# A change to a kernel

A Trainium2 kernel in raw Bass. Each change is traced through the code before it is run; then its result is given, and at the end why.

## The inputs

The reference program's inputs, by name, type and shape:

~~~text
L0_attn_x: float32 [8, 512, 128]
L0_attn_ln1_w: float32 [128]
L0_attn_Wq: float32 [128, 128]
L0_attn_Wk: float32 [128, 128]
L0_attn_Wv: float32 [128, 128]
L0_attn_rel_bias: float32 [32, 16]
L0_attn_scale: float32 [16]
L0_attn_Wo: float32 [128, 128]
L0_attn_ln2_w: float32 [128]
L0_attn_W1: float32 [128, 512]
L0_attn_W2: float32 [512, 128]
L0_ffn_router_w: float32 [8, 128]
L0_ffn_gate_w: float32 [8, 352, 128]
L0_ffn_up_w: float32 [8, 352, 128]
L0_ffn_down_w: float32 [8, 128, 352]
~~~

## The kernel

This version passes the check below. Parts that the changes do not touch are left out, as marked.

~~~python
from contextlib import ExitStack
import numpy as np
import concourse.bass as bass
from concourse import mybir
ALU = mybir.AluOpType
ACT = mybir.ActivationFunctionType
AX = mybir.AxisListType.X
F32 = mybir.dt.float32
BF16 = mybir.dt.bfloat16
I32 = mybir.dt.int32
P = 128
NEG = -1.0e30
RING = 8
COPIES = 16
ROWS = 72
UNITS = 5
GROUPS = 4
NU = UNITS * GROUPS
LN_EPS = 1e-5
RMS_EPS = 1e-6
KQ_EPS = 1e-6
NO_ROW = 1 << 20
# ... lines 23 to 32 stand in the diff
EARLY = 16
EARLY_AT = 15
M1_USES = ("rx", "logits", "vsum", "o0", "o1", "yt", "wo", "zt", "h0", "h1", "h2", "h3", "ffn", "count")
ROUTE_USES = ("rx", "logits", "count")
def bucket_starts(buckets, max_distance):
    exact = buckets // 2
    d = np.arange(1, 4 * max_distance)
    big = exact + (np.log((d / exact).astype(np.float32)) / np.float32(np.log(max_distance / exact))
                   * (buckets - exact)).astype(np.int32)
    of = np.where(d < exact, d, np.minimum(big, buckets - 1))
    return [int(d[np.argmax(of >= r)]) for r in range(exact, buckets)]
def block_kernel(nc, x_d, ln1_d, wq_d, wk_d, wv_d, rel_d, scale_d, wo_d, ln2_d, w1_d, w2_d,
                 router_d, gate_d, up_d, down_d, out_d):
    NB, S, D = x_d.shape
    BUCKETS, H = rel_d.shape
    DH = D // H
    HID = w1_d.shape[1]
    E, I, _ = gate_d.shape
    T = S // P
    NT = NB * T
    NTOK = NB * S
    HC = HID // P
    IC = [(c * P, min(P, I - c * P)) for c in range((I + P - 1) // P)]
# ... lines 56 to 68 left out
    with ExitStack() as ctx:
        def sb(name, shape, dt=F32):
            return ctx.enter_context(nc.sbuf_tensor(name, shape, dt))
        def sem(name):
            return ctx.enter_context(nc.semaphore(name))
        X = sb("X", [P, NT, D])
        XA = sb("XA", [P, T, D])
# ... lines 76 to 86 left out
        assert 2 * E * I <= 8192
        WQKV = sb("WQKV", [P, 3 * D])
        WO = sb("WO", [P, D])
        W1 = sb("W1", [P, HID])
        W2 = sb("W2", [P, HC, D])
        RT = sb("RT", [P, E])
        LNW = sb("LNW", [P, 2])
        SCB = sb("SCB", [P, H])
        IDN = sb("IDN", [P, P])
        NIB = sb("NIB", [P, P], BF16)
        TRI = sb("TRI", [P, P])
        ONES = sb("ONES", [P, P])
        ST = sb("ST", [P, NT, 6])
# ... lines 100 to 105 stand in the diff
        XAR = sb("XAR", [P, T, D])
        XART = sb("XART", [P, S])
        XSUM = sb("XSUM", [P, NB])
        QK = sb("QK", [P, T, 2 * D])
        SQ = sb("SQ", [P, T, 2 * D])
        SS = sb("SS", [P, T * 2 * H])
        RSQ = sb("RSQ", [P, T * 2 * H])
        PF = sb("PF", [P, 2, S])
        PP = sb("PP", [P, 2, 3, S], BF16)
        OS = sb("OS", [P, 2, S])
        RD = sb("RD", [P, T, H])
        YN = sb("YN", [P, T, D])
        YT = sb("YT", [P, S])
        Y = sb("Y", [P, T, D])
        YJ = sb("YJ", [P, T, D])
        VROW = sb("VROW", [1, D])
        ZT = sb("ZT", [P, S])
        H1T = sb("H1T", [P, HC, S])
        A = sb("A", [P, T, D])
        STP = sb("STP", [P, 2, T, 6])
        MVP = sb("MVP", [P, 2, T, 2])
# ... lines 127 to 132 stand in the diff
        LG = sb("LG", [P, T, E])
        LG2 = sb("LG2", [P, T, E])
        OH = sb("OH", [P, 2, T, E])
        EQ = sb("EQ", [P, T, E])
        REV = sb("REV", [P, T, E])
        MX = sb("MX", [P, 4, T])
        EX = sb("EX", [P, T, E + 1])
        MM = sb("MM", [P, T, E])
        TB = sb("TB", [P, T + 1, E])
        POS = sb("POS", [P, T, E])
        PSEL = sb("PSEL", [P, 2, T, E])
        POSF = sb("POSF", [P, 2, T])
        IDX = [sb(f"IDX{r}", [P, 2, T], I32) for r in range(2)]
# ... lines 146 to 155 left out
        BR, CMR, RB = rows[:, 0:3 * P], rows[:, 3 * P:4 * P], rows[:, 4 * P:4 * P + BUCKETS]
# ... lines 157 to 167 left out
        SGB = [PF[:, r, 0:NIC * P] for r in range(2)]
        HTB = [QK[:, 2 * r:2 * r + 2, :].rearrange("p a b -> p (a b)")[:, 0:NIC * P] for r in range(2)]
        YS = [sb(f"YS{r}", [P, D])[:, :] for r in range(RING)]
        SC = ctx.enter_context(nc.psum_tensor("SC", [P, 2, 1024], F32))
        OA = ctx.enter_context(nc.psum_tensor("OA", [P, 2, 512], F32))
        M0 = ctx.enter_context(nc.psum_tensor("M0", [P, 512], F32))
        M1 = ctx.enter_context(nc.psum_tensor("M1", [P, 512], F32))
        x_in = [sem(f"x_in{i}") for i in range(4)]
        w_in = sem("w_in")
        rel_in = sem("rel_in")
        w2_in = sem("w2_in")
        const_rdy = sem("const_rdy")
        wq_rdy = sem("wq_rdy")
        bias_rows = sem("bias_rows")
        bias_dram = sem("bias_dram")
        bias_in = sem("bias_in")
        tab_raw = sem("tab_raw")
# ... lines 185 to 190 stand in the diff
        xar_rdy = sem("xar_rdy")
        m0_full, m0_free = sem("m0_full"), sem("m0_free")
        rest_full = sem("rest_full")
        nib_rdy = sem("nib_rdy")
        m1_full, m1_free = sem("m1_full"), sem("m1_free")
        v2f_rdy = sem("v2f_rdy")
        ss_rdy = sem("ss_rdy")
        rs_rdy = sem("rs_rdy")
        seed_rdy = sem("seed_rdy")
        qk_norm = sem("qk_norm")
        part1_rdy = sem("part1_rdy")
        part2_rdy = sem("part2_rdy")
        parts_out = sem("parts_out")
        kq_in = [sem("kq_in0"), sem("kq_in1")]
        qk_done = sem("qk_done")
        exp_done = sem("exp_done")
        mul_dve, mul_pool = sem("mul_dve"), sem("mul_pool")
        pv_done = sem("pv_done")
        o_out = sem("o_out")
        yn_rdy = sem("yn_rdy")
        ssy_rdy = sem("ssy_rdy")
# ... lines 212 to 217 stand in the diff
        xb2_rdy = sem("xb2_rdy")
        route_d = sem("route_d")
        route_e = sem("route_e")
        route_m = sem("route_m")
        route_w = sem("route_w")
        idx_rdy = sem("idx_rdy")
        dest_rdy = sem("dest_rdy")
        scattered = [sem("scattered0"), sem("scattered1")]
        dummy_out = sem("dummy_out")
        pad_rdy = sem("pad_rdy")
        pad_out = sem("pad_out")
        table_rdy = sem("table_rdy")
# ... lines 230 to 246 left out
        HX = NT // 4
        USES0 = 6
# ... lines 249 to 253 left out
        def drained(body, k):
            return use1(body, k) + 1
        def due(v, b, n):
            c, r = divmod(NU * b + n - v, NU)
            return c + 1 if r == 0 else -1
# ... lines 259 to 280 left out
        def copy_lot(copy, i, lot):
            todo = [(dst, SC[0:k, i % 2, P * j + c0:P * j + c0 + n])
                    for j, blk in enumerate(lot) for k, c0, n, at in pieces(*blk)
                    for dst in [WALL[0:k, at:at + n]]]
            for j, (dst, src) in enumerate(todo):
                ins = copy(dst, src)
            ins.then_inc(wt_free[i % 2], 1)
        def mul_first(eng, g, u):
            e = EB[u].rearrange("p (j c) -> p j c", j=2)
            h0 = col(g, 2 * u)
            tab = TAB[:, h0:h0 + 3:2, :].rearrange("p j (a c) -> p j a c", a=3)[:, :, 0:3:2, :]
            v = e[:, :, 0:256].rearrange("p j (a c) -> p j a c", a=2)
            return eng.tensor_tensor(v, v, tab, ALU.mult)
        def mul_mid(eng, g, u):
            e = EB[2 + u].rearrange("p (j c) -> p j c", j=2)
            h0 = col(g, 2 * u)
            a, z = e[:, :, 0:256], e[:, :, 384:512]
            return [eng.tensor_tensor(a, a, TAB[:, h0:h0 + 3:2, P:3 * P], ALU.mult),
                    eng.tensor_tensor(z, z, TAB[:, h0:h0 + 3:2, P:2 * P], ALU.mult)]
        def store(sp, b):
            sp.wait_ge(f_out[b % 2], b // 2 + 1)
            sp.dma_start(out_v[:, T * b:T * (b + 1), :], X[:, T * b:T * (b + 1), :]).then_inc(out_done[b % 2], 16)
# ... lines 303 to 308 left out
        def weights_offset(eng, s):
            at = slice(s, s + 1) if isinstance(s, int) else bass.ds(s, 1)
            return eng.value_load(SRI[0:1, 1, at], min_val=0, max_val=(E - 1) * WEXP)
        @block.sync
        def _(sp):
            def load_x(i):
                sp.dma_start(X[:, HX * i:HX * (i + 1), :], x_v[:, HX * i:HX * (i + 1), :]).then_inc(x_in[i], 16)
# ... lines 316 to 341 left out
            def stack(b):
                r = b % 2
                for m in range(2):
                    sp.wait_ge(m0_free, USES0 * b + 5 + m)
                    sp.dma_start(parts_d.ap()[r, m].rearrange("c p t -> p c t"), PP[:, m, :, :]).then_inc(parts_out, 16)
                sp.wait_ge(parts_out, 32 * (b + 1))
                for half in range(2):
                    hs = slice(8 * half, 8 * half + 8)
                    if b > 0:
                        sp.wait_ge(qk_done, NU * (b - 1) + NU // 2 * (half + 1))
                    at = 2 * r * 3 * P * S + 8 * half * S
                    for c in range(3):
                        sp.dma_start(KS[24 * c:24 * c + 24, hs, :],
                                     bass.AP(parts_d, at + 3 * P * S, [[H * S, DH], [P * S, 3], [1, 8 * S]])
                                     ).then_inc(kq_in[half], 16)
                        sp.dma_start(QS[24 * c:24 * c + 24, hs, :],
                                     bass.AP(parts_d, at + c * P * S, [[H * S, DH], [0, 3], [1, 8 * S]])
# ... lines 359 to 369 left out
            def load(s, r, it):
                at = slice(s, s + 1) if isinstance(s, int) else bass.ds(s, 1)
                row = sp.value_load(SRI[0:1, 0, at], min_val=0, max_val=DUMMY)
# ... lines 373 to 376 left out
            for r in range(2):
                sp.wait_ge(scattered[r], 16 * (NT - (2 * T if r == (NB - 1) % 2 else 0)))
# ... lines 379 to 385 left out
            for r in range(2):
                sp.wait_ge(scattered[r], 16 * NT)
# ... lines 388 to 403 left out
        def _(pe):
            def take0(b, k):
                if USES0 * b + k > 0:
                    pe.wait_ge(m0_free, USES0 * b + k)
            def take1(body, k):
                if use1(body, k) > 0:
                    pe.wait_ge(m1_free, use1(body, k))
            def turn4(bank, src):
                for t in range(T):
                    mm = pe.transpose(bank[:, P * t:P * (t + 1)], src[:, t, :], IDN[:, :])
                return mm
            def pre_xt(b):
                take0(b, 0)
                pe.wait_ge(xar_rdy, b + 1)
                turn4(M0, XAR).then_inc(m0_full, 1)
            def pre_qk(b, i):
# ... lines 420 to 425 left out
                mm.then_inc(m0_full, 1)
            def pre_val(b):
# ... lines 428 to 430 left out
                mm.then_inc(m0_full, 1)
            def pre_turn(b, m):
# ... lines 433 to 437 left out
                mm.then_inc(m0_full, 1)
# ... lines 439 to 466 left out
            def pv(b, g, vals, t, q0, n, probs, first=False, last=False):
                for j in range(4):
                    h = col(g, j)
                    mm = pe.matmul(OA[32 * j:32 * j + 32, g // 2, q0:q0 + n], vals[:, t, 32 * h:32 * h + 32], probs(j),
                                   start=first, stop=last, skip_group_check=True)
                return mm
            def pv01(b, g):
                pe.wait_ge(mul_dve, 16 * b + 4 * g + 1)
                pe.wait_ge(mul_pool, 12 * b + 3 * g + 1)
                pe.wait_ge(m0_free, USES0 * b + 4)
# ... lines 477 to 489 left out
            def pv4(b, g):
                pe.wait_ge(mul_dve, 16 * b + 4 * g + 4)
                e = lambda j: EB[4][:, 256 * j:256 * j + 256]
                pv(b, g, V2[b % 2], 2, 256, 256, e, last=g % 2 == 1).then_inc(pv_done, 1)
            def ffn(body, tiles):
                take1(body, "ffn")
                pe.wait_ge(m1_free, drained(body, "h3"))
# ... lines 497 to 501 left out
            def on_m1(body, k):
                b = body - 2 if k in ROUTE_USES else body - 1
                take1(body, k)
                if k in ("o0", "o1"):
# ... lines 506 to 511 left out
                elif k == "vsum":
                    mm = pe.matmul(M1[0:1, 0:P], XSUM[:, b:b + 1], WQKV[:, 2 * D:3 * D], start=True, stop=True)
                elif k == "yt":
                    pe.wait_ge(yn_rdy, b + 1)
                    mm = turn4(M1, YN)
                elif k == "wo":
                    pe.wait_ge(m1_free, drained(body, "yt"))
# ... lines 519 to 522 left out
                elif k == "zt":
                    pe.wait_ge(m1_free, drained(body, "wo"))
                    mm = turn4(M1, Y)
                elif k in ("h0", "h1", "h2", "h3"):
                    c = int(k[1])
                    pe.wait_ge(m1_free, drained(body, "zt"))
# ... lines 529 to 531 left out
                elif k == "ffn":
                    mm = ffn(body, range(T // 2, T))
                elif k == "rx":
                    pe.wait_ge(xb_rdy, b + 1)
                    for t in range(T):
                        mm = pe.transpose(M1[:, P * t:P * (t + 1)], XB[b % 2][:, t, 0, 0:D], IDN[:, :])
                elif k == "logits":
                    pe.wait_ge(m1_free, drained(body, "rx"))
# ... lines 540 to 547 left out
            def weights(n, lot):
# ... lines 549 to 552 left out
                for i, (kind, a, c) in enumerate(lot):
                    dst = SC[:, n % 2, P * i:P * (i + 1)]
                    pe.wait_ge(stg_in[2 if kind == "d" else a], 16)
                    if kind == "gu":
                        mm = pe.transpose(dst, (WG_N, WU_N)[a][:, c, :], IDN[:, :])
                    else:
                        i0, k = IC[c]
                        mm = pe.transpose(dst[0:k, :], WD_N[:, a, i0:i0 + k], IDN[:, :])
                mm.then_inc(wt_full, 1)
            def xt(s, r, nload):
# ... lines 563 to 565 left out
            def gu(s, r):
# ... lines 567 to 569 left out
                for m in range(2):
                    for c, (i0, n) in enumerate(IC):
                        mm = pe.matmul(SC[0:n, r % 2, 512 * m + P * c:512 * m + P * (c + 1)], WSEL[r % 2][:, I * m + i0:I * m + i0 + n],
                                       XGT[r % 2], start=True, stop=True)
                mm.then_inc(gu_full, 1)
            def down(s, r, off):
# ... lines 576 to 578 left out
                for c, (i0, n) in enumerate(IC):
# ... lines 580 to 584 left out
            def step(s, r, it):
                if not isinstance(s, int) or s + 1 not in (EARLY, STILES, STILES + 1):
                    xt(s + 1, r + 1, 16 * (it + 1 + (r + 1) // RING))
# ... lines 588 to 591 left out
            def early(s):
                if s == 0:
                    pe.wait_ge(table_rdy, 1)
                    pe.wait_ge(m0_free, USES0 * NB)
# ... lines 596 to 613 left out
            PRE = PE_AT[0]
            for b in range(NB + 2):
                at = PE_AT[b >= NB]
                for n in range(NU):
# ... lines 618 to 628 left out
                    if 1 <= due(PRE["val"], b, n) < NB:
                        pre_val(due(PRE["val"], b, n))
                    for m in range(2):
                        if 1 <= due(PRE[f"turn{m}"], b, n) < NB:
                            pre_turn(due(PRE[f"turn{m}"], b, n), m)
                        for k in range(2):
                            if 1 <= due(PRE[f"peel{m}{k}"], b, n) < NB:
                                peel(due(PRE[f"peel{m}{k}"], b, n), m, k)
                    if 2 <= due(PRE["xt"], b, n) < NB:
                        pre_xt(due(PRE["xt"], b, n))
                    for i in range(2):
                        if 2 <= due(PRE[f"qk{i}"], b, n) < NB:
                            pre_qk(due(PRE[f"qk{i}"], b, n), i)
                    for k in uses(b):
                        if k == "ffn" and n == at["ffn_a"]:
                            ffn(b, range(T // 2))
                        if n == at[k]:
# ... lines 646 to 651 left out
            xt(EARLY, 0, 16 * (EARLY // RING + 1))
# ... lines 653 to 658 left out
        def _(act):
            def exp_unit(b, n):
                u = n % UNITS
                act.wait_ge(qk_done, NU * b + n + 1)
                done = 3 * (GROUPS * b + n // UNITS) + (-2, -2, -1, -1, 0)[u]
                if done > 0:
                    act.wait_ge(pv_done, done)
                act.activation(EB[u], SC[:, n % 2, :], ACT.Exp).then_inc(exp_done, 1)
            def pre_copy(b, k):
                act.wait_ge(m0_full, USES0 * b + k + 1)
# ... lines 669 to 671 left out
                if k < 3:
                    if k == 1 and b >= 1:
                        act.wait_ge(ss_rdy, b)
                    ts = slice(2 * (k - 1), 2 * k)
                    act.activation(QK[:, ts, :], M0[:, :], ACT.Copy)
                    act.activation(SQ[:, ts, :], M0[:, :], ACT.Square).then_inc(m0_free, 1)
                    return
                if b == 0:
                    act.wait_ge(v2_const, 2)
                if b >= 2:
                    act.wait_ge(pv_done, 12 * (b - 1))
                v2 = V2[b % 2].rearrange("p t (n s) -> p t n s", s=64)
                v = M0[:, :].rearrange("p (t n a d) -> p t n a d", t=T, a=2, d=DH)
                act.activation(v2[:, :, :, 0:8], v[:, :, :, 0, :], ACT.Copy)
                act.activation(v2[:, :, :, 48:56], v[:, :, :, 1, :], ACT.Copy).then_inc(m0_free, 1)
            def root_seeds(b):
                act.wait_ge(ss_rdy, b + 1)
                if b > 0:
                    act.wait_ge(qk_norm, b)
# ... lines 691 to 696 stand in the diff
                    act.wait_ge(parts_out, 32 * b)
                act.activation(PP[:, m, 0, :], M0[:, :], ACT.Copy).then_inc(part1_rdy, 1)
            def second_part(b, m):
                act.wait_ge(rest_full, 4 * b + 2 * m + 1)
                act.activation(PP[:, m, 1, :], M0[:, :], ACT.Copy).then_inc(part2_rdy, 1)
            def third_part(b, m):
                act.wait_ge(rest_full, 4 * b + 2 * m + 2)
                act.activation(PP[:, m, 2, :], M0[:, :], ACT.Copy).then_inc(m0_free, 1)
            def out_bank(b, bank):
                act.wait_ge(pv_done, 12 * b + 6 * (bank + 1))
                if b > 0:
                    act.wait_ge(m1_full, use1(b, "o1") + 1)
                act.activation(OS[:, bank, :], OA[:, bank, :], ACT.Copy).then_inc(o_out, 1)
            def evac(body, k):
                act.wait_ge(m1_full, use1(body, k) + 1)
                dst, func = {"yt": (YT[:, :], ACT.Copy), "zt": (ZT[:, :], ACT.Copy),
                             "rx": (XBT[:, :], ACT.Copy)}.get(k) or (H1T[:, int(k[1]), :], ACT.Relu)
                act.activation(dst, M1[:, :], func).then_inc(m1_free, 1)
# ... lines 715 to 717 left out
            def silu(s, r):
                act.wait_ge(gu_full, s + 1)
                for k, c0, c1 in CHUNKS:
                    ins = act.activation(SGB[r % 2][0:k, c0:c1], SC[0:k, r % 2, c0:c1], ACT.Silu)
                ins.then_inc(sg_rdy, 1)
            def evac_y(s, r):
                act.wait_ge(y_full, s + 1)
                act.activation(YS[r % RING], OA[:, 0, 0:P], ACT.Copy, scale=XG[r % RING][:, D:D + 1]).then_inc(ys_rdy, 1)
            def step(s, r):
                if not isinstance(s, int) or s + 1 not in (EARLY, STILES, STILES + 1):
                    evac_x(s + 1, r + 1)
                if not isinstance(s, int) or s < STILES:
                    silu(s, r)
                if not isinstance(s, int) or s >= 1:
# ... lines 732 to 737 stand in the diff
            for m in range(2):
# ... lines 739 to 744 stand in the diff
            act.activation(CF[:, :], CF[:, :], ACT.Exp).then_inc(tab_exp, 1)
            act.wait_ge(tab_raw, 1)
            act.activation(TAB, TAB, ACT.Exp).then_inc(tab_exp, 1)
            for b in range(NB + 2):
                at = ACT_AT[b >= NB]
                for n in range(NU):
                    if b < NB:
                        exp_unit(b, n)
                    if 1 <= due(PRE["seed"], b, n) < NB:
                        root_seeds(due(PRE["seed"], b, n))
                    if 1 <= due(PRE["val"], b, n) < NB:
                        pre_copy(due(PRE["val"], b, n), 3)
                    for m in range(2):
                        if 1 <= due(PRE[f"part{m}"], b, n) < NB:
                            first_part(due(PRE[f"part{m}"], b, n), m)
                        if 1 <= due(PRE[f"half{m}"], b, n) < NB:
# ... lines 761 to 769 stand in the diff
                        out_bank(b - 1, 1)
                    if n == at["ysq"] and 1 <= b <= NB:
                        act.wait_ge(m1_free, drained(b, "wo"))
                        if b >= 2:
                            act.wait_ge(yroot_rdy, b - 1)
                        for t in range(T):
                            ins = act.activation(YJ[:, t, :], Y[:, t, :], ACT.Square, accum_out=SSY[:, t:t + 1])
                        ins.then_inc(ssy_rdy, 1)
                    for k in uses(b):
                        if k in at and n == at[k]:
                            evac(b, k)
                    if b >= 2 and n == at["xb2"]:
                        act.wait_ge(xb_rdy, b - 1)
                        x2 = XB[b % 2]
                        act.activation(x2[:, :, 1, 0:D], x2[:, :, 0, 0:D], ACT.Copy).then_inc(xb2_rdy, 1)
                    if b >= 2 and n == at["rexp"]:
# ... lines 786 to 802 left out
            for b in range(NB):
                act.wait_ge(f_rstd, b + 1)
                for t in range(T):
                    y = FY[b][:, 0, t, :]
                    ins = act.activation(y, y, ACT.Identity, bias=NM[:, b % 2, t:t + 1], scale=RZ[:, b % 2, t:t + 1])
                ins.then_inc(f_ln, 1)
        @block.vector
        def _(dve):
            steps = [0]
            def link(ins):
                steps[0] += 1
                ins.then_inc(dve_step, 1)
                dve.wait_ge(dve_step, steps[0])
# ... lines 816 to 824 left out
            def statistics(i0, n):
                for i in range(i0, i0 + n):
                    last = dve.bn_stats(ST[:, i, :], X[:, i, :])
                link(last)
                for i in range(i0, i0 + n):
                    last = dve.bn_aggr(MV[:, i, :], ST[:, i, :])
                link(last)
                a, u, w = NWA[:, 0:n], NWB[:, 0:n], NWC[:, 0:n]
                var, rs = MV[:, i0:i0 + n, 1], RS0[:, i0:i0 + n]
                link(dve.tensor_scalar(a, var, LN_EPS, None, ALU.add))
                rsqrt(rs, a, u)
                link(dve.tensor_tensor(w, rs, rs, ALU.mult))
# ... lines 837 to 860 stand in the diff
                                  WRAW[:, D * m:D * (m + 1)].rearrange("p (h d) -> p h d", h=H), LNW[:, 0:1], None, ALU.mult)
            dve.tensor_scalar(WQKV[:, 2 * D:3 * D], WRAW[:, 2 * D:3 * D], LNW[:, 0:1], None, ALU.mult).then_inc(wq_rdy, 1)
            dve.wait_ge(rel_in, 16 * N_REL)
            link(dve.tensor_scalar(RB[:, :], RB[:, :], SCP[:, 0:1], None, ALU.mult))
            dve.memset(BR[:, 0:P + 1], NEG)
            exact = BUCKETS // 2
            dve.tensor_copy(BR[:, P + 1:P + exact], RB[:, 1:exact])
            ends = starts[1:] + [2 * P]
            for r in range(exact, BUCKETS):
                a, z = starts[r - exact], ends[r - exact]
                last = dve.tensor_copy(BR[:, P + a:P + z], RB[:, r:r + 1].broadcast_to([H, z - a]))
            link(last)
            link(dve.tensor_reduce(GM[:, :], BR[:, P + 1:3 * P], AX, ALU.max))
            link(dve.tensor_scalar(BR[:, P + 1:3 * P], BR[:, P + 1:3 * P], GM[:, 0:1], None, ALU.subtract))
# ... lines 875 to 877 left out
            def norm_sums(b):
                dve.wait_ge(m0_free, USES0 * b + 3)
# ... lines 880 to 882 left out
            def norm_roots(b):
# ... lines 884 to 888 left out
                rs = RSQ[:, :].rearrange("p (t m h) -> p t m h", t=T, m=2)
                dve.tensor_tensor(rs[:, :, 0, :], rs[:, :, 0, :], SCB[:, :].unsqueeze(1).broadcast_to([P, T, H]), ALU.mult
                                  ).then_inc(rs_rdy, 1)
            def norm_apply(b):
                dve.wait_ge(rs_rdy, b + 1)
                rs = RSQ[:, :].rearrange("p (t m h) -> p t m h", t=T, m=2)
                for t in range(T):
                    v = QK[:, t, :].rearrange("p (m d h) -> p m d h", m=2, h=H)
                    last = dve.tensor_tensor(v, v, rs[:, t].unsqueeze(2).broadcast_to([P, 2, DH, H]), ALU.mult)
                last.then_inc(qk_norm, 1)
            def mul(b, n):
                g, u = divmod(n, UNITS)
                heads = slice(col(g, 0), col(g, 3) + 1, 2)
# ... lines 902 to 909 left out
            def post(body, k):
                b = body - 1
                dve.wait_ge(m1_full, use1(body, k) + 1)
                if k in ("o0", "o1"):
# ... lines 914 to 916 left out
                    for i in range(2):
                        last = dve.tensor_tensor(YN[:, t0 + i, :].rearrange("p (n d) -> p n d", d=DH), v[:, i, :, 0:DH],
                                                 RD[:, t0 + i, :].unsqueeze(2).broadcast_to([P, H, DH]), ALU.mult)
                    last.then_inc(m1_free, 1)
                    if k == "o1":
                        dve.wait_ge(m1_free, use1(body, k) + 1)
                        dve.tensor_copy(YN[0:1, 0, :], VROW[0:1, :]).then_inc(yn_rdy, 1)
                elif k == "vsum":
                    dve.tensor_scalar(VROW[0:1, :], M1[0:1, 0:P], 1.0 / S, None, ALU.mult).then_inc(m1_free, 1)
                    dve.wait_ge(m1_free, use1(body, k) + 1)
                elif k == "wo":
                    dve.wait_ge(xa_rdy, b + 1)
                    dve.tensor_tensor(Y[:, :, :].rearrange("p t d -> p (t d)"), M1[:, :],
                                      XA[:, :, :].rearrange("p t d -> p (t d)"), ALU.add).then_inc(m1_free, 1)
                elif k == "ffn":
                    dve.wait_ge(yroot_rdy, b + 1)
                    for t in range(T):
                        last = dve.scalar_tensor_tensor(A[:, t, :], M1[:, P * t:P * (t + 1)], RZ[:, 0, t:t + 1], Y[:, t, :],
                                                        ALU.mult, ALU.add)
                    last.then_inc(m1_free, 1)
                    dve.wait_ge(m1_free, use1(body, k) + 1)
            def stats(src, r, done):
                for t in range(T):
                    last = dve.bn_stats(STP[:, r, t, :], src[:, t, :])
                link(last)
                for t in range(T):
                    last = dve.bn_aggr(MVP[:, r, t, :], STP[:, r, t, :])
                last.then_inc(done, 1)
            def take_logits(b):
                dve.wait_ge(m1_full, use1(b + 2, "logits") + 1)
                dve.tensor_copy(LG[:, :, :].rearrange("p t e -> p (t e)"), M1[:, 0:T * E]).then_inc(m1_free, 1)
            def top2(b):
                dve.wait_ge(m1_free, use1(b + 2, "logits") + 1)
                lg = LG
                for k in range(2):
                    link(dve.tensor_reduce(MX[:, k, :], lg[:, :, :], AX, ALU.max))
                    link(dve.tensor_tensor(EQ[:, :, :], lg[:, :, :], bc(MX[:, k, :], [P, T, E]), ALU.is_equal))
# ... lines 954 to 956 left out
                    if k == 0:
                        link(dve.scalar_tensor_tensor(LG2[:, :, :], OH[:, 0], NEG, LG[:, :, :], ALU.mult, ALU.add))
                        lg = LG2
                dve.tensor_tensor(MM[:, :, :], OH[:, 0], OH[:, 1], ALU.add).then_inc(route_m, 1)
                dve.tensor_tensor(EX[:, :, 0:E], LG[:, :, :], bc(MX[:, 0, :], [P, T, E]), ALU.subtract)
                dve.tensor_tensor(EX[:, :, E], MX[:, 1, :], MX[:, 0, :], ALU.subtract).then_inc(route_d, 1)
            def place(b):
# ... lines 964 to 967 left out
                dve.tensor_copy(XB[r][:, :, 0, D], MX[:, 3, :])
                dve.tensor_tensor(XB[r][:, :, 1, D], MX[:, 3, :], EX[:, :, E], ALU.mult).then_inc(route_w, 1)
# ... lines 970 to 973 left out
                for k in range(2):
                    last = dve.tensor_tensor(PSEL[:, k], OH[:, k], POS[:, :, :], ALU.mult)
                last.then_inc(m1_free, 1)
                dve.wait_ge(m1_free, use1(b + 2, "count") + 1)
                dve.tensor_copy(TB[:, 0, :], TB[:, T, :])
                link(dve.tensor_reduce(POSF[:, :, :], PSEL[:, :, :, :], AX, ALU.add))
                if b >= 2:
                    dve.wait_ge(scattered[r], 16 * 2 * T * (b // 2))
                dve.tensor_copy(IDX[r][:, :, :], POSF[:, :, :]).then_inc(idx_rdy, 1)
                dve.wait_ge(idx_rdy, b + 1)
            def expert_tiles(last):
                link(dve.tensor_tensor(NTF[:, 0, :], TB[:, T, :], EROW[:, :], ALU.subtract))
                link(dve.tensor_scalar(NTE[:, :], NTF[:, 0, :], float(P - 1) if last else 0.0, None, ALU.add))
                link(dve.tensor_scalar(NTE[:, :], NTE[:, :], 7, None, ALU.logical_shift_right))
                link(dve.tensor_copy(NTF[:, 0, :], NTE[:, :]))
                link(dve.tensor_tensor(NTF[:, 0, :], NTF[:, 0, :], AE[:, 0:E], ALU.subtract))
                dve.tensor_tensor_scan(NTF[:, 1, :], ONES[:, 0:E], NTF[:, 0, :], 0.0, ALU.mult, ALU.add)
                link(dve.tensor_tensor(NTF[:, 2, :], AE[:, 1:E + 1], AE[:, 0:E], ALU.subtract))
                link(dve.tensor_tensor(NTF[:, 2, :], NTF[:, 2, :], NTF[:, 0, :], ALU.subtract))
# ... lines 993 to 1007 left out
            def early_counts():
                link(dve.tensor_scalar(NTF[:, 1, :], NTF[:, 1, :], float(EARLY), None, ALU.min))
                dve.tensor_copy(AE[:, 0:1], NTF[:, 1, 0:1])
                link(dve.tensor_tensor(AE[:, 1:E], NTF[:, 1, 1:E], NTF[:, 1, 0:E - 1], ALU.subtract))
            def hidden(s, r):
                dve.wait_ge(sg_rdy, s + 1)
                for k, c0, c1 in CHUNKS:
                    ins = dve.tensor_tensor(HTB[r % 2][0:k, c0:c1], SGB[r % 2][0:k, c0:c1], SC[0:k, r % 2, 512 + c0:512 + c1],
                                            ALU.mult)
                ins.then_inc(h_rdy, 1)
            def select(s, r):
                dve.tensor_copy(WSEL[r % 2], WALL[:, bass.ds(weights_offset(dve, s), 2 * I)]).then_inc(wsel_rdy, 1)
            def step(s, r):
                if not isinstance(s, int) or s + 1 not in (EARLY, STILES):
                    select(s + 1, r + 1)
                hidden(s, r)
            dve.memset(AE[:, :], 0.0)
            norm_sums(0)
# ... lines 1026 to 1032 stand in the diff
            dve.memset(TAB[0:1, :, 0:1], 1.0).then_inc(tab_rdy, 1)
            dve.wait_ge(tab_rdy, 1)
            dve.wait_ge(w2_in, 16 * N_W2)
            dve.tensor_scalar(W1[:, :], W1R, LNW[:, 1:2], None, ALU.mult).then_inc(wq_rdy, 1)
            dve.wait_ge(const_rdy, 1)
            dve.tensor_copy(TB[:, 0, :], EROW[:, :])
            PRE = DVE_AT[0]
            if PRE["norm0"] < 0:
                norm_sums(1)
            for b in range(NB + 2):
                at = DVE_AT[b >= NB]
                for n in range(NU):
                    if b < NB and n % UNITS in (0, 2, 4):
                        dve.wait_ge(exp_done, NU * b + n + 1)
                        mul(b, n)
                    if 1 <= due(PRE["norm0"], b, n) < NB:
                        norm_sums(due(PRE["norm0"], b, n))
                    if 1 <= due(PRE["norm1"], b, n) < NB:
# ... lines 1051 to 1062 stand in the diff
                        if n == at["top2"]:
                            top2(b - 2)
                        if n == at["place"]:
                            place(b - 2)
                            if b == NB + 1:
                                dve.tensor_copy(PADI[:, :], TB[:, T, :]).then_inc(pad_rdy, 1)
                    if b >= NB and n == at["tab0"]:
                        expert_tiles(b > NB)
                    if b >= NB and n == at["tab1"]:
                        if b == NB:
                            slot_table(0, EARLY)
                            early_counts()
                        else:
# ... lines 1076 to 1106 stand in the diff
                            dve.wait_ge(pv_done, 3 * GROUPS * NB)
                            copy_lot(dve.tensor_copy, i, lot)
                    for s in early_tile(b, n):
                        if s == 0:
                            for i in range(2):
                                dve.wait_ge(wt_free[i], (NWT + 1 - i) // 2)
                            dve.wait_ge(table_rdy, 1)
                            select(0, 0)
                        step(s, s % RING)
            dve.wait_ge(table_rdy, 2)
            select(EARLY, 0)
            with dve.Fori(EARLY // RING, STILES // RING - 1) as it:
                for r in range(RING):
# ... lines 1120 to 1122 left out
            for b in range(NB + 2):
# ... lines 1124 to 1129 left out
                if b >= 2 and b % 2 == 0:
                    c = b - 2
                    dve.wait_ge(f_ln, c + 1)
                    x1 = X[:, T * c:T * (c + 1), :]
                    dve.tensor_tensor(x1, x1, FY[c][:, 0], ALU.add).then_inc(f_out[0], 1)
        @block.gpsimd
        def _(pool):
            steps = [0]
            def link(ins):
                steps[0] += 1
                ins.then_inc(pool_step, 1)
                pool.wait_ge(pool_step, steps[0])
# ... lines 1142 to 1144 left out
            pool.memset(MH[:, :], -0.5)
# ... lines 1146 to 1159 left out
                v = V2[r].rearrange("p t (n s) -> p t n s", s=64)
                pool.memset(v[:, :, :, 8:16], 1.0)
                pool.memset(v[:, :, :, 56:64], 1.0).then_inc(v2_const, 1)
            pool.wait_ge(v2_const, 2)
            def far_values(b):
                pool.wait_ge(m0_free, USES0 * b + 4)
                if b == 0:
                    pool.wait_ge(tab_exp, 1)
                if b >= 2:
                    pool.wait_ge(pv_done, 12 * (b - 1))
                for t in range(2):
                    last = pool.tensor_tensor(V2F[b % 2][:, t, :].rearrange("p (h s) -> p h s", h=H),
# ... lines 1172 to 1180 stand in the diff
                    pool.wait_ge(xb2_rdy, b + 1)
                    pool.wait_ge(xb_rdy, b + 1)
                    pool.iota(XB[r][:, :, :, D + 1].bitcast(I32), pattern=[[P, T], [NTOK, 2]], base=S * b,
                              channel_multiplier=1).then_inc(dest_rdy, 1)
                    pool.wait_ge(dest_rdy, b + 1)
                    pool.wait_ge(idx_rdy, b + 1)
                    pool.wait_ge(route_w, b + 1)
                for k in range(2):
                    pool.indirect_dma_start(out=slots_d.ap(), out_offset=bass.IndirectOffsetOnAxis(ap=IDX[r][:, k, t:t + 1], axis=0),
                                            in_=XB[r][:, t, k, :], in_offset=None).then_inc(scattered[r], 16)
            def put(s, r):
                pool.wait_ge(ys_rdy, s + 1)
# ... lines 1193 to 1198 left out
            PRE = POOL_AT[0]
            for b in range(NB + 2):
                at = POOL_AT[b >= NB]
                for n in range(NU):
                    g, u = divmod(n, UNITS)
                    if b < NB and u in (1, 3):
                        pool.wait_ge(exp_done, NU * b + n + 1)
                        if u == 1:
                            mul_first(pool, g, 1).then_inc(mul_pool, 1)
                        else:
                            for i in mul_mid(pool, g, 1):
                                i.then_inc(mul_pool, 1)
                    if 1 <= due(PRE["far"], b, n) < NB:
                        far_values(due(PRE["far"], b, n))
                    if 1 <= b <= NB:
                        c = b - 1
                        if n == at["yroot"]:
                            pool.wait_ge(ssy_rdy, c + 1)
# ... lines 1217 to 1226 stand in the diff
                                scatter(body - 2, t)
                    for s in early_tile(b, n):
                        if s >= 1:
                            put(s - 1, (s - 1) % RING)
            for s in range(EARLY - 1, STILES):
                put(s, s % RING)
            for b in range(NB + 1):
                if b < NB:
                    r = b % 2
                    pool.wait_ge(f_stat, b + 1)
                    if b >= 2:
                        pool.wait_ge(f_ln, b - 1)
                    link(pool.tensor_scalar(RZ[:, r, :], MVP[:, r, :, 1], 1.0, LN_EPS, ALU.mult, ALU.add))
                    pool.tensor_scalar(NM[:, r, :], MVP[:, r, :, 0], -1.0, None, ALU.mult)
                    link(pool.tensor_tensor(RZ[:, r, :], RZ[:, r, :], MH[:, :], ALU.pow))
                    pool.tensor_tensor(NM[:, r, :], NM[:, r, :], RZ[:, r, :], ALU.mult).then_inc(f_rstd, 1)
                if b >= 2 and b % 2 == 0:
                    c = b - 1
                    pool.wait_ge(f_ln, c + 1)
                    x1 = X[:, T * c:T * (c + 1), :]
                    pool.tensor_tensor(x1, x1, FY[c][:, 0], ALU.add).then_inc(f_out[1], 1)
# ... lines 1248 to 1264 left out
~~~

## The check

Each version is built for the chip and then run in the instruction-level simulator with its race detector on. The run must end, and the outputs must be finite and agree with the reference within bounds. A version can fail by a data race, a semaphore race, a deadlock, NaN or inf, wrong values, a read of memory that it has not written, or a refusal by the build. The simulator fills memory that was never written with NaN and refuses most reads of bytes that still belong to an earlier tile.

## Change 1, to the kernel above

~~~diff
--- before.py
+++ after.py
@@ -23,10 +23,10 @@
 RSQRT_SEED = float(0x5F3759DF)
 PE_AT = (dict(val=0, turn0=6, turn1=10, xt=-5, qk0=-4, qk1=-2, rx=1, logits=3, vsum=2, o0=4, o1=5, yt=6, wo=7, zt=8, h0=9, h1=10, h2=11, h3=12, ffn_a=13, ffn=13, count=16, peel00=8, peel01=9, peel10=11, peel11=12),
     dict(rx=0, logits=2, vsum=2, count=3, o0=5, o1=5, yt=6, wo=7, zt=8, h0=9, h1=10, h2=11, h3=12, ffn_a=12, ffn=15))
-ACT_AT = (dict(val=3, seed=0, xt=-5, qk0=-4, qk1=-3, out0=15, out1=2, rx=1, rexp=16, yt=6, ysq=13, zt=8, h0=9, h1=10, h2=11, h3=12, xb2=5, part0=6, half0=8, last0=9, part1=10, half1=11, last1=12),
-    dict(out1=3, rx=0, xb2=1, rexp=3, yt=6, zt=8, ysq=10, h0=9, h1=10, h2=11, h3=12))
-DVE_AT = (dict(norm0=-2, norm1=0, norm2=1, xa=6, xar=-10, lg=1, top2=8, vsum=0, o0=2, o1=4, wo=6, ffn=12, ln=16, place=17, xb=18),
-    dict(lg=2, top2=2, vsum=2, place=3, tab0=11, tab1=11, o0=4, o1=5, xa=6, wo=7, ffn=16, ln=18, xb=19))
+ACT_AT = (dict(val=3, seed=0, xt=-5, qk0=-4, qk1=-3, out0=15, out1=2, rx=1, rexp=16, yt=6, ysq=13, zt=8, h0=9, h1=10, h2=11, h3=12, xb2=5, part0=6, half0=8, last0=9, part1=10, half1=11, last1=12, xar=-7, xa=5, ln=15, xb=18),
+    dict(out1=3, rx=0, xb2=1, rexp=3, yt=6, zt=8, ysq=10, h0=9, h1=10, h2=11, h3=12, xa=5, ln=16, xb=19))
+DVE_AT = (dict(norm0=-2, norm1=0, norm2=1, stat=-10, lg=1, top2=8, vsum=0, o0=2, o1=4, wo=6, ffn=12, x1=16, place=17),
+    dict(lg=2, top2=2, vsum=2, place=3, tab0=11, tab1=11, o0=4, o1=5, wo=7, ffn=16, x1=18))
 POOL_AT = (dict(far=6, yroot=12, aroot=13, xroot=13, sc0=18, sc1=21, sc2=25, sc3=26),
     dict(yroot=7, aroot=16, xroot=17, sc0=4, sc1=5, sc2=6, sc3=6))
 WEIGHTS_AT = 4
@@ -100,6 +100,7 @@
         MV = sb("MV", [P, NT, 2])
         RS0 = sb("RS0", [P, NT])
         RR0 = sb("RR0", [P, NT])
+        NM0 = sb("NM0", [P, 2, NT])
         NWA = sb("NWA", [P, P])
         NWB = sb("NWB", [P, P])
         NWC = sb("NWC", [P, P])
@@ -127,6 +128,7 @@
         SSY = sb("SSY", [P, T])
         RZ = sb("RZ", [P, 4, T])
         NM = sb("NM", [P, 2, T])
+        NMP = sb("NMP", [P, 2, T])
         MH = sb("MH", [P, T])
         XB = [sb(f"XB{r}", [P, T, 2, ROW]) for r in range(2)]
         XBT = sb("XBT", [P, S])
@@ -185,6 +187,7 @@
         tab_exp = sem("tab_exp")
         tab_rdy = sem("tab_rdy")
         v2_const = sem("v2_const")
+        st_rdy = sem("st_rdy")
         xa_rdy = sem("xa_rdy")
         dve_step = sem("dve_step")
         pool_step = sem("pool_step")
@@ -212,6 +215,7 @@
         yroot_rdy = sem("yroot_rdy")
         a_stat = sem("a_stat")
         a_rstd = sem("a_rstd")
+        a_ln = sem("a_ln")
         x1_stat = sem("x1_stat")
         x1_rstd = sem("x1_rstd")
         xb_rdy = sem("xb_rdy")
@@ -691,6 +695,21 @@
                 act.activation(RSQ[:, :], SS[:, :], ACT.Ln).then_inc(seed_rdy, 1)
                 act.wait_ge(seed_rdy, 2 * b + 1)
                 act.activation(RSQ[:, :], RSQ[:, :], ACT.Exp, scale=-0.5).then_inc(seed_rdy, 1)
+            def norm(dst, src, nm, rs):
+                for t in range(T):
+                    ins = act.activation(dst[:, t, 0:D], src[:, t, :], ACT.Identity, bias=nm[:, t:t + 1], scale=rs[:, t:t + 1])
+                return ins
+            def xar(b):
+                act.wait_ge(st_rdy, 1 if b == 0 else 2 + b // 2)
+                if b > 0:
+                    act.wait_ge(m0_full, USES0 * (b - 1) + 1)
+                ts = slice(T * b, T * (b + 1))
+                norm(XAR, X[:, ts, :], NM0[:, 1, ts], RR0[:, ts]).then_inc(xar_rdy, 1)
+            def xa(b):
+                if b > 0:
+                    act.wait_ge(m1_free, drained(b, "wo"))
+                ts = slice(T * b, T * (b + 1))
+                norm(XA, X[:, ts, :], NM0[:, 0, ts], RS0[:, ts]).then_inc(xa_rdy, 1)
             def first_part(b, m):
                 act.wait_ge(m0_full, USES0 * b + 5 + m)
                 if b > 0:
@@ -732,6 +751,7 @@
                     evac_y(s - 1, r - 1)
             PRE = ACT_AT[0]
             act.preload_act_table_set("natural_log_exp_and_others")
+            xar(0)
             for k in range(4):
                 pre_copy(0, k)
             root_seeds(0)
@@ -739,6 +759,7 @@
                 first_part(0, m)
                 second_part(0, m)
                 third_part(0, m)
+            xar(1)
             for k in range(3):
                 pre_copy(1, k)
             act.wait_ge(bias_in, 16 * (P // COPIES + 2))
@@ -761,9 +782,24 @@
                             second_part(due(PRE[f"half{m}"], b, n), m)
                         if 1 <= due(PRE[f"last{m}"], b, n) < NB:
                             third_part(due(PRE[f"last{m}"], b, n), m)
+                    if 2 <= due(PRE["xar"], b, n) < NB:
+                        xar(due(PRE["xar"], b, n))
                     for k, name in enumerate(("xt", "qk0", "qk1")):
                         if 2 <= due(PRE[name], b, n) < NB:
                             pre_copy(due(PRE[name], b, n), k)
+                    if 1 <= b <= NB:
+                        c = b - 1
+                        x1 = X[:, T * c:T * (c + 1), :]
+                        if n == at["xa"]:
+                            xa(c)
+                        if n == at["ln"]:
+                            act.wait_ge(a_rstd, c + 1)
+                            norm(A, A, NMP[:, 0, :], RZ[:, 1, :]).then_inc(a_ln, 1)
+                        if n == at["xb"]:
+                            act.wait_ge(x1_rstd, c + 1)
+                            if c >= 2:
+                                act.wait_ge(scattered[c % 2], 16 * 2 * T * (c // 2))
+                            norm(XB[c % 2][:, :, 0, :], x1, NMP[:, 1, :], RZ[:, 2, :]).then_inc(xb_rdy, 1)
                     if b < NB and n == at["out0"]:
                         out_bank(b, 0)
                     if n == at["out1"] and 1 <= b <= NB:
@@ -837,24 +873,12 @@
                 link(dve.tensor_tensor(w, w, var, ALU.mult))
                 link(dve.tensor_scalar(a, w, RMS_EPS, None, ALU.add))
                 rsqrt(w, a, u)
+                mean = MV[:, i0:i0 + n, 0]
+                dve.scalar_tensor_tensor(NM0[:, 0, i0:i0 + n], mean, -1.0, rs, ALU.mult, ALU.mult)
                 link(dve.tensor_tensor(RR0[:, i0:i0 + n], w, rs, ALU.mult))
-            def xar(b):
-                if b > 0:
-                    dve.wait_ge(m0_full, USES0 * (b - 1) + 1)
-                for t in range(T):
-                    i = T * b + t
-                    last = dve.tensor_scalar(XAR[:, t, :], X[:, i, :], MV[:, i, 0:1], RR0[:, i:i + 1], ALU.subtract, ALU.mult)
-                last.then_inc(xar_rdy, 1)
-            def xa(b):
-                if b > 0:
-                    dve.wait_ge(m1_free, drained(b, "wo"))
-                for t in range(T):
-                    i = T * b + t
-                    last = dve.tensor_scalar(XA[:, t, :], X[:, i, :], MV[:, i, 0:1], RS0[:, i:i + 1], ALU.subtract, ALU.mult)
-                last.then_inc(xa_rdy, 1)
+                dve.scalar_tensor_tensor(NM0[:, 1, i0:i0 + n], mean, -1.0, RR0[:, i0:i0 + n], ALU.mult, ALU.mult).then_inc(st_rdy, 1)
             dve.wait_ge(x_in[0], 16)
             statistics(0, T)
-            xar(0)
             dve.wait_ge(w_in, 16 * N_W)
             for m in range(2):
                 dve.tensor_scalar(WQKV[:, D * m:D * (m + 1)].rearrange("p (d h) -> p h d", h=H),
@@ -1026,7 +1050,6 @@
             norm_roots(0)
             norm_apply(0)
             statistics(T, HX - T)
-            xar(1)
             dve.wait_ge(bias_in, 16 * (P // COPIES + 2))
             dve.tensor_tensor(TAB[:, :, 0:P], TAB[:, :, P:2 * P], CMB, ALU.subtract).then_inc(tab_raw, 1)
             dve.wait_ge(tab_exp, 2)
@@ -1051,12 +1074,10 @@
                         norm_roots(due(PRE["norm1"], b, n))
                     if 1 <= due(PRE["norm2"], b, n) < NB:
                         norm_apply(due(PRE["norm2"], b, n))
-                    c = due(PRE["xar"], b, n)
-                    if 2 <= c < NB:
-                        if c % 2 == 0:
-                            dve.wait_ge(x_in[c // 2], 16)
-                            statistics(T * c, HX)
-                        xar(c)
+                    c = due(PRE["stat"], b, n)
+                    if 2 <= c < NB and c % 2 == 0:
+                        dve.wait_ge(x_in[c // 2], 16)
+                        statistics(T * c, HX)
                     if b >= 2:
                         if n == at["lg"]:
                             take_logits(b - 2)
@@ -1076,31 +1097,17 @@
                             slot_table(EARLY, STILES - EARLY)
                     if 1 <= b <= NB:
                         c = b - 1
-                        if n == at["xa"]:
-                            xa(c)
                         for k in ("vsum", "o0", "o1", "wo"):
                             if n == at[k]:
                                 post(b, k)
                         if n == at["ffn"]:
                             post(b, "ffn")
                             stats(A, 0, a_stat)
-                        if n == at["ln"]:
-                            dve.wait_ge(a_rstd, c + 1)
-                            for t in range(T):
-                                last = dve.tensor_scalar(A[:, t, :], A[:, t, :], MVP[:, 0, t, 0:1], RZ[:, 1, t:t + 1],
-                                                         ALU.subtract, ALU.mult)
-                            link(last)
+                        if n == at["x1"]:
+                            dve.wait_ge(a_ln, c + 1)
                             x1 = X[:, T * c:T * (c + 1), :]
                             link(dve.tensor_tensor(x1, x1, A[:, :, :], ALU.add))
                             stats(x1, 1, x1_stat)
-                        if n == at["xb"]:
-                            dve.wait_ge(x1_rstd, c + 1)
-                            if c >= 2:
-                                dve.wait_ge(scattered[c % 2], 16 * 2 * T * (c // 2))
-                            for t in range(T):
-                                last = dve.tensor_scalar(XB[c % 2][:, t, 0, 0:D], X[:, T * c + t, :], MVP[:, 1, t, 0:1],
-                                                         RZ[:, 2, t:t + 1], ALU.subtract, ALU.mult)
-                            last.then_inc(xb_rdy, 1)
                     for i, lot in lots_at(b, n):
                         if i % 2 == 1:
                             dve.wait_ge(wt_full, i + 1)
@@ -1172,9 +1179,14 @@
                                               V2[b % 2][:, t, :].rearrange("p (h s) -> p h s", h=H),
                                               CF[:, :].unsqueeze(2).broadcast_to([P, H, 32]), ALU.mult)
                 last.then_inc(v2f_rdy, 1)
-            def inv_root(k, src, scale, eps, done):
+            def inv_root(k, src, scale, eps, done, mean=None):
                 link(pool.tensor_scalar(RZ[:, k, :], src, scale, eps, ALU.mult, ALU.add))
-                pool.tensor_tensor(RZ[:, k, :], RZ[:, k, :], MH[:, :], ALU.pow).then_inc(done, 1)
+                ins = pool.tensor_tensor(RZ[:, k, :], RZ[:, k, :], MH[:, :], ALU.pow)
+                if mean is not None:
+                    pool.tensor_scalar(NMP[:, k - 1, :], mean, -1.0, None, ALU.mult)
+                    link(ins)
+                    ins = pool.tensor_tensor(NMP[:, k - 1, :], NMP[:, k - 1, :], RZ[:, k, :], ALU.mult)
+                ins.then_inc(done, 1)
             def scatter(b, t):
                 r = b % 2
                 if t == 0:
@@ -1217,10 +1229,10 @@
                             inv_root(0, SSY[:, :], 1.0 / D, RMS_EPS, yroot_rdy)
                         if n == at["aroot"]:
                             pool.wait_ge(a_stat, c + 1)
-                            inv_root(1, MVP[:, 0, :, 1], 1.0, LN_EPS, a_rstd)
+                            inv_root(1, MVP[:, 0, :, 1], 1.0, LN_EPS, a_rstd, MVP[:, 0, :, 0])
                         if n == at["xroot"]:
                             pool.wait_ge(x1_stat, c + 1)
-                            inv_root(2, MVP[:, 1, :, 1], 1.0, LN_EPS, x1_rstd)
+                            inv_root(2, MVP[:, 1, :, 1], 1.0, LN_EPS, x1_rstd, MVP[:, 1, :, 0])
                     for body in (b - 1, b):
                         for t in range(T):
                             if body >= 2 and n + NU * (b - body) == POOL_AT[body >= NB][f"sc{t}"]:
~~~

### Trace

1. Hunks in order.
- Tables: DVE loses xa, xar, ln and xb, and gains stat=-10 and x1=16/18. ACT gains xar=-7, xa=5, ln=15/16 and xb=18/19.
- New buffers: NM0 [P,2,NT] and NMP [P,2,T].
- New semaphores: st_rdy and a_ln.
- ACT gains `norm`, `xar` and `xa`, the prologue calls xar(0) and xar(1), and the loop blocks xar, xa, ln and xb. They touch XAR, XA, A, XB, X, RZ, NMP, NM0, RR0 and RS0.
- DVE `statistics` writes NM0 and increments st_rdy; its xar and xa are removed.
- In the DVE loop "xar" becomes "stat", "ln" shrinks to x1 behind a_ln, and xb is removed.
- Pool `inv_root` takes a mean and writes NMP. The aroot and xroot calls pass MVP means.

2. `statistics`. NM0[:,0] = mean * -1 * rs reads MV and RS0. MV was linked after bn_aggr, and rs was already read by the linked multiply into w. RR0 is linked before NM0[:,1] reads it. That last write carries st_rdy, and DVE is a strict FIFO with the increment on its last instruction, so NM0[:,0] is covered as well. The algebra x*RR0 - mean*RR0 equals (x - mean)*RR0. Operands are SBUF fp32, with one immediate and two tensors.

3. st_rdy counts. The M0 and M1 banks of 512 columns suggest T=4. `x_in[c // 2]` with c even and four x_in semaphores fits NB=8, NT=32, HX=8. The calls are (0,4) giving 1, (4,4) giving 2, then c=2,4,6 giving 3,4,5. The waits are b=0: 1, b=1: 2, b=2 and 3: 3, b=6 and 7: 5. Every value matches the call that covers the tiles, and the input DMA is ordered through DVE's x_in wait.

4. xar placement. `due(-7,b,n)` fires at n=13 for batch b+2; stat fires at n=10; PE's pre_xt and ACT's pre_copy fire at n=15. At b=0, ACT runs xar(2) after st_rdy 3 and m0_full >= 7, which is pre_xt(1), the last reader of XAR. PE at n=15 waits xar_rdy 3. No cycle appears: ACT's exp at 13 needs only pv_done 12b+5. In the prologue, xar(1) waits st_rdy 2 and DVE reaches that after norm_apply(0), which needs root_seeds(0), earlier on ACT.

5. xa. For c=0 there is no new wait, but ACT already passed st_rdy for that batch in xar(c). XA's old reader is `wo` of the previous body, covered by `drained(b, "wo")`. DVE adds into X only after a_ln, and ACT issues that after xa(c). Closed.

6. Could ln/x1/xroot deadlock at b=1? Pool n=13: the mul comes first, then aroot (waits a_stat from DVE n=12), then xroot (waits x1_stat from DVE n=16). DVE n=16 waits a_ln from ACT n=15, which waits a_rstd, already issued by Pool before xroot. ACT's exp at 15 needs pv_done 12b+7, whose Pool part is unit 11, before 13. ACT's exp at 17 needs 12b+8, whose Pool part is unit 13, also issued before xroot. ACT xb at 18 needs Pool's x1_rstd. It moves. The tail (16, 17; DVE 16, 18; ACT 16, 19) follows the same order; the helpers for lots and early tiles are not printed.

7. Waits removed from DVE. The x1_rstd wait used to protect MVP[:,1] from the next stats. Now DVE x1(c+1) waits a_ln c+2, which ACT issues after xb(c) has waited x1_rstd c+1, so the Pool read is finished. The scattered wait used to protect `XB[r][:, :, 0, D]` in `place`. DVE reaches place(b) only after take_logits, behind PE rx, which waits xb_rdy b+1, behind ACT's scattered wait. Pool's rewrite of RZ[:,2] waits x1_stat, which follows a_ln, which follows the previous xb. All three have a chain.

8. `inv_root` with a mean, at aroot, b=1, c=0, k=1. The emitted Pool stream, in issue order:
(a) `tensor_scalar(RZ[:,1,:], ...)`, linked: say pool_step = s, waited.
(b) `ins = pool.tensor_tensor(RZ[:, k, :], ..., ALU.pow)`, no increment yet.
(c) `pool.tensor_scalar(NMP[:, k - 1, :], mean, -1.0, None, ALU.mult)`, no increment at all.
(d) `link(ins)`: the increment goes on `ins`, which is (b), and Pool waits pool_step >= s+1.
(e) `tensor_tensor(NMP[:, 0, :], NMP[:, 0, :], RZ[:, 1, :], ALU.mult)`, then a_rstd.

9. Does the wait in (d) cover (c)? The increment fires when (b) completes. (c) was issued after (b), so completion of (b) says nothing of (c). (e) reads NMP[:,0] written by (c), and also rewrites it. RZ is covered; NMP is not. The final stage of the kernel orders this differently: `pool.tensor_scalar(NM...)` comes before `link(pool.tensor_tensor(RZ...pow))`, so the linked instruction is the later one and covers both writes.

10. Is Pool's own order enough for (c) to (e)? Each core serves its own 16 partitions in both instructions, so the cross-core case in the Trainium skill's GPSIMD page does not apply directly. However, that page defines completion by writes that have drained into SBUF and says completion does not hold back the next Pool instruction; it gives no guarantee that a following instruction sees an unfinished write. Elsewhere in the printed Pool code each such read-after-write has a wait: the v2_const wait, the RZ link, the dest_rdy wait and the final-stage link. No later semaphore wait stands between (c) and (e). The accesses are to the same 4 fp32 per partition, so a race detector that orders by semaphores sees an unordered write and read.

11. Remaining places: norm on XB takes `[:, :, 0, :]` and slices 0:D, so column D and the iota column stay untouched. In-place A is covered by a_stat then a_rstd, and the DVE read by a_ln. Identity belongs to every activation set. The added SBUF is 256+32 bytes per partition; the total cannot be formed.

12. Weighing: waits, counts and moved reads close on their chains. What stays open is NMP in `inv_root`: the link sits on the pow issued before the write that needed covering. It is met at the first aroot (b=1, n=13), in every schedule and on every body, whether or not the values happen to come out right. The forecast is a data race on NMP reported by the detector.

Verdict before the run: it fails with a data race (chance of passing: 9 in 100).

### Result

The version failed with a data race.

~~~text
RaceCondition: Single-core race (core 0)
READ(NMP) without proper synchronization with prior op WRITE(NMP) which is Pool instruction #56, but this READ is only synchronized with Pool instructions through #55.
Prior Instruction I-9101 :  PL TensorScalarPtr out=[dt.float32@NMP_set:[[8, 128], [1, 4]]] in=[dt.float32@MVP_set:[[16, 128], [2, 4]], -1] op0=AluOpType.mult reverse0=False op1=AluOpType.bypass reverse1=False apply_transpose=False is_tensor_scalar_addr=False is_scalar_tensor_tensor=False is_tensor_tensor_scan=False negate_second_output=False 
Current Instruction I-9103 :  PL TensorTensor wait:S[pool_step]>=7 out=[dt.float32@NMP_set:[[8, 128], [1, 4]]] in=[dt.float32@NMP_set:[[8, 128], [1, 4]], dt.float32@RZ_set+4:[[16, 128], [1, 4]]] op=AluOpType.mult  update:S[a_rstd]++1
~~~

## Trying a fix

Steps 8 and 9 found this fault: instruction #56, I-9101, is the write of `NMP` by -1, and I-9103, which waits for `pool_step` 7, is synchronized only through #55, the pow. The repair must let the linked increment come from the later of the two writes, as the final stage does with `NM`.

~~~diff
--- before.py
+++ after.py
@@ -1182,7 +1182,8 @@
             def inv_root(k, src, scale, eps, done, mean=None):
                 link(pool.tensor_scalar(RZ[:, k, :], src, scale, eps, ALU.mult, ALU.add))
+                if mean is not None:
+                    pool.tensor_scalar(NMP[:, k - 1, :], mean, -1.0, None, ALU.mult)
                 ins = pool.tensor_tensor(RZ[:, k, :], RZ[:, k, :], MH[:, :], ALU.pow)
                 if mean is not None:
-                    pool.tensor_scalar(NMP[:, k - 1, :], mean, -1.0, None, ALU.mult)
                     link(ins)
                     ins = pool.tensor_tensor(NMP[:, k - 1, :], NMP[:, k - 1, :], RZ[:, k, :], ALU.mult)
~~~

The write of `NMP` now precedes the linked pow, so the wait before the product covers both, in the order that the final stage already uses. No count changes, and the call without a mean emits what it did. The remaining risk is a second fault that the first one hid: the moved reads of `X`, `A` and `MVP`, the `st_rdy` counts, or `NM0[:, 0]` under an increment on a later instruction. The trace closes these chains, which outweighs that risk. Chance of passing: 77 in 100.

The patched version passed the check.

The run confirms that the moved Pool write settles the race, and that the chains which the trace closed hold in the simulator; the patched version was not run on a chip. The patch cures the fault: the linked increment now sits on the later of the two writes. It keeps the whole change and adds no wait. The printed code shows no other place to mend.

## Why change 1 failed

The deciding rule comes from the message: a wait covers the compute instruction that carries the increment and earlier compute instructions of that engine, not a later one. Before the change only the pow followed the link in `inv_root`, with `done` on it, and the mean went straight into the Vector engine's `ALU.subtract`, so no later instruction of the helper read a Pool write that its waits had not covered.

For the chip the matter is unclear (not run). Both operands start at the same partition, so each core reads what it wrote. The Trainium skill's GPSIMD page measures stale reads across cores, and counts completion from writes that have drained.

The trace in hindsight. The forecast was right, and for the real cause. Steps 8 and 9 decided it, and they hold. The recount gives the same values: `st_rdy` 1 to 5, `m0_full` 7 for xar(2), and `pv_done` 12b+5, 12b+7 and 12b+8 for exp at 13, 15 and 17. The message settles T=4, and that the detector wants order between these two Pool instructions, a write and a read of the same 4 fp32 per partition, although both are on the same partitions, which step 10 had inferred. It confirms the `aroot` call. The deadlock and tail checks in step 6 leaned partly on left-out lines; the patched version ran through the same schedule in the simulator.

To carry over. When a helper gains a second independent write before a shared link, and no other wait or explicit drain follows that write, check which instruction carries the increment: it must be the last one issued whose result the next instruction reads, or a later compute instruction of the same engine, and a variable may still hold an earlier one.
